# A change to a kernel

A Trainium2 kernel in raw Bass. Each change is traced through the code before it is run; then its result is given, and at the end why.

## The inputs

From the reference program:

~~~python
kernel_name = 'mk_gnn_ffn_d2_gnn_r8_5c246f'
~~~

The reference program's inputs, by name, type and shape:

~~~text
x: float32 [6250, 256]
src: int32 [206250]
dst: int32 [206250]
edge_weight: float32 [206250]
L0_gnn_W: float32 [256, 256]
L0_ffn_router_w1: float32 [256, 128]
L0_ffn_router_b1: float32 [128]
L0_ffn_router_w2: float32 [128, 6]
L0_ffn_router_b2: float32 [6]
L0_ffn_expert_w1: float32 [6, 256, 256]
L0_ffn_expert_b1: float32 [6, 256]
L0_ffn_expert_w2: float32 [6, 256, 256]
L0_ffn_expert_b2: float32 [6, 256]
L0_ffn_expert_w3: float32 [6, 256, 256]
L0_ffn_expert_b3: float32 [6, 256]
L1_gnn_W: float32 [2, 128, 256]
L1_gnn_b: float32 [2, 128]
L1_gnn_a: float32 [2, 256]
L1_ffn_gate_w: float32 [256, 16]
L1_ffn_gate_b: float32 [16]
L1_ffn_w1: float32 [16, 256, 512]
L1_ffn_b1: float32 [16, 512]
L1_ffn_w2: float32 [16, 512, 256]
L1_ffn_b2: float32 [16, 256]
L1_ffn_gamma: float32 [256]
L1_ffn_beta: float32 [256]
~~~

## The kernel

This version passes the check below. Parts that the changes do not touch are left out, as marked.

~~~python
from contextlib import ExitStack, contextmanager
import concourse.bass as bass
from concourse import mybir
ALU = mybir.AluOpType
ACT = mybir.ActivationFunctionType
AX = mybir.AxisListType
F32 = mybir.dt.float32
BF16 = mybir.dt.bfloat16
I32 = mybir.dt.int32
P = 128
EPS = 1e-5
SLOPE = 0.2
N, D, EDGES = 6250, 256, 206250
# ... lines 14 to 18 left out
CHUNK = 26
NCHUNK = LANE // CHUNK
BUCKETS = NT + 1
assert NCHUNK * CHUNK == LANE and NCHUNK % 2 == 0
GROUP = 256
GB = GROUP // P
RING = 8
# ... lines 26 to 31 left out
HD = D // 2
HW = HD + 1
# ... lines 34 to 64 left out
    def sem(name):
        own.append(nc.alloc_semaphore(name=name))
        return own[-1]
# ... lines 68 to 74 left out
def widen(ap, n):
    return ap.unsqueeze(2).to_broadcast([ap.shape[0], ap.shape[1], n])
def sort_and_project(nc, sem, bank, c, a, dram):
    with ExitStack() as ctx, stage(nc, sem) as (sem, pool_sem):
        sb = lambda n, s, d: ctx.enter_context(nc.sbuf_tensor(n, s, d))
        X, ident, tri, ones, iota = c["X"], c["ident"], c["tri"], c["ones"], c["iota"]
# ... lines 81 to 93 left out
        member = sb("member", [P, BUCKETS, CHUNK], F32)
        ranks = sb("ranks", [P, BUCKETS, CHUNK], F32)
        own = sb("own", [P, BUCKETS, CHUNK], F32)
        first_col = sb("first_col", [P, BUCKETS], F32)
        run = sb("run", [P, BUCKETS], F32)
# ... lines 99 to 153 left out
        psC = bank[1]
# ... lines 155 to 158 left out
        with nc.Block() as block:
            @block.sync
            def _(sp):
# ... lines 162 to 171 left out
                sp.dma_start(X[:, 0:NT - 1, :], a["x"][0:full, :].rearrange(
                    "(t p) d -> p t d", p=P)).then_inc(x_in, 16)
                sp.dma_start(X[0:LAST, NT - 1, :], a["x"][full:N, :]).then_inc(x_in, 16)
# ... lines 175 to 225 left out
            def _(dve):
                steps = Count()
                def link(ins):
                    ins.then_inc(dve_done, 1)
                    dve.wait_ge(dve_done, steps.next())
# ... lines 231 to 233 left out
                nc.vector.memset(X[:, NT - 1, :], 0.0).then_inc(pads_set, 1)
# ... lines 235 to 243 left out
                for b in range(BUCKETS):
                    link(nc.vector.tensor_scalar(hits[:, :], tile_h[:, :], float(b), None, ALU.is_equal,
# ... lines 246 to 250 left out
                link(nc.vector.tensor_scalar(groups_i[:, 0, :], psC[:, BUCKETS:2 * BUCKETS], float(GROUP - 1), None,
# ... lines 252 to 256 left out
                link(nc.vector.tensor_tensor_scan(group_end[:, :], ones[:, 0:BUCKETS], groups[:, :], 0.0,
                                                  ALU.mult, ALU.add))
                link(nc.vector.tensor_tensor(group_start[:, :], group_end[:, :], groups[:, :], ALU.subtract))
                link(nc.vector.memset(group_start[:, NT:NT + 1], float(NGROUP)))
                link(nc.vector.scalar_tensor_tensor(run[:, :], group_start[:, :], float(GROUP), psC[:, 0:BUCKETS],
                                                    ALU.mult, ALU.add))
                link(nc.vector.tensor_tensor(past[:, :, :], spread(group_end[:, 0:NT], NQ),
                                             widen(group_no[:, :], NT), ALU.is_le))
                link(nc.vector.tensor_reduce(tid_f[:, :], past[:, :, :], AX.X, ALU.add))
                nc.vector.tensor_scalar(tid_i[:, :], tid_f[:, :], float(NT - 1), None, ALU.min).then_inc(tid_ready, 1)
                def rank(t0, s, wait_slot):
                    link(nc.vector.tensor_tensor(member[:, :, :], bucket_iota[:, :, :],
                                                 spread(tile_f[:, bass.ds(t0, CHUNK)], BUCKETS), ALU.is_equal))
                    link(nc.vector.tensor_copy(first_col[:, :], member[:, :, 0]))
                    link(nc.vector.tensor_tensor(member[:, :, 0], member[:, :, 0], run[:, :], ALU.add))
                    link(nc.vector.tensor_tensor_scan(ranks[:, :, :].rearrange("p b t -> p (b t)"),
                                                      carry_mask[:, :, :].rearrange("p b t -> p (b t)"),
                                                      member[:, :, :].rearrange("p b t -> p (b t)"), 0.0,
                                                      ALU.mult, ALU.add))
                    link(nc.vector.tensor_copy(member[:, :, 0], first_col[:, :]))
                    nc.vector.tensor_copy(run[:, :], ranks[:, :, CHUNK - 1])
                    link(nc.vector.tensor_tensor(own[:, :, :], member[:, :, :], ranks[:, :, :], ALU.mult))
                    link(nc.vector.tensor_reduce(pos_f[:, :], own[:, :, :].rearrange("p b t -> p t b"), AX.X,
# ... lines 280 to 286 left out
                def step(i, first):
                    steps.enter(i, 2 * RANK_LINKS + 2 * 3 + 2, 0 if first else 1)
                    for s in range(2):
# ... lines 290 to 293 left out
                        link(nc.vector.bn_stats(stats[:, s, :], X[:, i * 2 + s, :]))
# ... lines 295 to 302 left out
                        nc.vector.tensor_scalar(xn[:, s, :], X[:, i * 2 + s, :], moments[:, s, 0:1],
                                                rstd[:, s:s + 1], ALU.subtract, ALU.mult).then_inc(xn_ready, 1)
# ... lines 305 to 310 left out
                link(nc.vector.bn_stats(stats[:, 0, :], X[:, t, :]))
# ... lines 312 to 317 left out
                nc.vector.tensor_scalar(xn[:, 0, :], X[:, t, :], moments[:, 0, 0:1],
                                        rstd[:, 0:1], ALU.subtract, ALU.mult).then_inc(xn_ready, 1)
# ... lines 320 to 352 left out
            def _(pe):
# ... lines 354 to 361 left out
                nc.tensor.matmul(psC[:, 0:BUCKETS], tri[:, :], lane_count[:, :], start=True, stop=True)
                nc.tensor.matmul(psC[:, BUCKETS:2 * BUCKETS], ones[:, :], lane_count[:, :], start=True,
# ... lines 364 to 385 left out
def gather_sum0(nc, sem, bank, c, dram):
    with ExitStack() as ctx, stage(nc, sem) as (sem, pool_sem):
        sb = lambda n, s, d: ctx.enter_context(nc.sbuf_tensor(n, s, d))
        X, iota, tid = c["X"], c["iota"], c["tid"]
        rec = sb("b_rec", [P, RING, GB, REC], I32)
        rec_f = rec[:, :, :, :].bitcast(F32)
        rows = sb("b_rows", [P, RING, GB, D], F32)
# ... lines 393 to 397 left out
        added = sem("b_added")
        turn = sem("b_turn")
        LAG = 4
        with nc.Block() as block:
# ... lines 402 to 411 left out
            def _(pool):
                def gather(i, k, first):
                    pool.wait_ge(rec_in[k], i * 16 + 16)
                    pool.sem_inc(turn, 1)
                    for e in range(GB):
                        nc.gpsimd.indirect_dma_start(
                            rows[:, k, e, :], None, dram["table0"][:, :],
# ... lines 419 to 421 left out
            def _(dve):
                def build(i, k):
                    dve.wait_ge(rec_in[k], i * 16 + 16)
                    for e in range(GB):
                        last = nc.vector.tensor_scalar(spot[:, k, e, :], iota[:, :], rec_f[:, k, e, 0:1],
                                                       rec_f[:, k, e, 1:2], ALU.is_equal, ALU.mult)
                    last.then_inc(spot_ready, 1)
                def add(i, k, very_first=False):
                    dve.wait_ge(summed, i * RING + (k + 1))
                    if not very_first:
                        dve.wait_ge(added, i * RING + k)
                    dve.sem_inc(turn, 1)
                    t = dve.value_load(tid[0:1, bass.ds(i * RING + k, 1)], min_val=0, max_val=NT - 1)
                    nc.vector.tensor_tensor(X[:, bass.ds(t, 1), :].rearrange("p a d -> p (a d)"),
                                            X[:, bass.ds(t, 1), :].rearrange("p a d -> p (a d)"),
                                            bank[k % RING][:, 0:D], ALU.add).then_inc(added, 1)
# ... lines 438 to 445 left out
            def _(pe):
                def total(i, k, first):
                    pe.wait_ge(spot_ready, i * RING + (k + 1))
                    if not first:
                        pe.wait_ge(added, i * RING + (k + 1 - RING))
                    pe.wait_ge(rows_in[k], (i + 1) * (16 * GB))
                    for e in range(GB):
                        last = nc.tensor.matmul(bank[k][:, 0:D], spot[:, k, e, :], rows[:, k, e, :],
# ... lines 454 to 469 left out
LOT = 7
NLOT = NT // LOT
assert NLOT * LOT == NT
# ... lines 473 to 478 left out
def each_tile(engine, jobs):
# ... lines 480 to 488 left out
    with engine.Fori(peel, NLOT) as i:
        lot(i)
    for s in range(longest):
        for job, lag in jobs:
            if s < lag:
                job(NLOT, s - lag)
def norm_all(nc, dve, link, steps, turn, X, stats, moments, mr, var_ready, dev_ready):
    with dve.Fori(0, NLOT) as i:
        steps.enter(i, 3)
        for s in range(LOT):
            last = nc.vector.bn_stats(stats[:, s, :], X[:, i * LOT + s, :])
# ... lines 500 to 507 left out
    steps.leave(NLOT)
# ... lines 509 to 511 left out
def route(nc, sem, bank, c, a, dram, layer, m):
    E = m["E"]
    L = layer
    hidden = "router_w1" in m
    with ExitStack() as ctx, stage(nc, sem) as (sem, pool_sem):
        sb = lambda n, s, d: ctx.enter_context(nc.sbuf_tensor(f"r{L}_{n}", s, d))
        X, ident, tri, ones = c["X"], c["ident"], c["tri"], c["ones"]
# ... lines 519 to 534 left out
        member = sb("member", [P, E, 2 * NT], F32)
        ranks = sb("ranks", [P, E, 2 * NT], F32)
        carry_mask = sb("carry_mask", [P, E, 2 * NT], F32)
        run = sb("run", [P, 6, E], F32)
# ... lines 539 to 569 left out
        psC = bank[7]
        NW = 4 if hidden else 2
        H_LAG, LOGIT_LAG = 1, (3 if hidden else 2)
        with nc.Block() as block:
            @block.sync
            def _(sp):
# ... lines 576 to 584 left out
                with sp.Fori(0, NLOT) as i:
# ... lines 586 to 593 left out
                for s in range(LOT):
                    sp.wait_ge(xn_out[s], 16 * NLOT)
# ... lines 596 to 602 left out
            def _(dve):
                steps = Count()
                def link(ins):
                    ins.then_inc(dve_done, 1)
                    dve.wait_ge(dve_done, steps.next())
                norm_all(nc, dve, link, steps, turn, X, stats, moments, mr, var_ready, dev_ready)
                def norm(i, s):
# ... lines 610 to 612 left out
                    nc.vector.tensor_scalar(xn[:, s, :], X[:, i * LOT + s, :], mr[:, bass.ds(i * LOT + s, 1), 0],
                                            mr[:, bass.ds(i * LOT + s, 1), 1], ALU.subtract,
                                            ALU.mult).then_inc(xn_ready, 1)
                def logit(i, s):
                    dve.wait_ge(l_summed, i * LOT + (s + 1))
                    dve.sem_inc(turn, 1)
                    nc.vector.tensor_tensor(logits[:, bass.ds(i * LOT + s, 1), :].rearrange("p a e -> p (a e)"),
                                            psL[s % LOT % RH], b2[:, :], ALU.add).then_inc(l_ready, 1)
                dve.wait_ge(w_in, 16 * NW)
                each_tile(dve, [(norm, 0), (logit, LOGIT_LAG + 1)])
                dve.wait_ge(l_ready, NT)
                dve.wait_ge(consts_set, 2)
                v = logits
                if m["softmax"]:
                    link(nc.vector.tensor_reduce(top[:, 0, :], logits[:, :, :], AX.X, ALU.max))
                    nc.vector.tensor_tensor(tmp[:, :, :], logits[:, :, :], widen(top[:, 0, :], E),
                                            ALU.subtract).then_inc(exp_asked, 1)
                    dve.wait_ge(exp_ready, 1)
                    link(nc.vector.tensor_reduce(top[:, 0, :], tmp[:, :, :], AX.X, ALU.add))
                    link(nc.vector.reciprocal(top[:, 1, :], top[:, 0, :]))
                    link(nc.vector.tensor_tensor(logits[:, :, :], tmp[:, :, :], widen(top[:, 1, :], E), ALU.mult))
                for k in range(2):
                    link(nc.vector.tensor_reduce(top[:, k, :], v[:, :, :], AX.X, ALU.max))
                    link(nc.vector.tensor_tensor(tmp[:, :, :], v[:, :, :], widen(top[:, k, :], E), ALU.is_equal))
                    link(nc.vector.tensor_tensor(tmp[:, :, :], tmp[:, :, :], eno[:, :, :], ALU.mult))
                    link(nc.vector.tensor_reduce(top[:, 2, :], tmp[:, :, :], AX.X, ALU.min))
                    link(nc.vector.tensor_tensor(hot[k][:, :, :], eno[:, :, :], widen(top[:, 2, :], E), ALU.is_equal))
                    if k == 0:
                        link(nc.vector.scalar_tensor_tensor(v[:, :, :], hot[0][:, :, :], -3.0e38, v[:, :, :],
                                                            ALU.mult, ALU.add))
                nc.vector.tensor_tensor(top[:, 2, :], top[:, 1, :], top[:, 0, :], ALU.subtract).then_inc(exp_asked, 1)
                dve.wait_ge(exp_ready, 2 if m["softmax"] else 1)
                link(nc.vector.tensor_scalar(top[:, 3, :], top[:, 2, :], 1.0, None, ALU.add))
                link(nc.vector.reciprocal(gates[:, 0, :], top[:, 3, :]))
                link(nc.vector.tensor_tensor(gates[:, 1, :], gates[:, 0, :], top[:, 2, :], ALU.mult))
                link(nc.vector.tensor_tensor(tmp[:, :, :], hot[0][:, :, :], widen(gates[:, 0, :], E), ALU.mult))
                link(nc.vector.tensor_tensor(gates_by[:, :, :], hot[1][:, :, :], widen(gates[:, 1, :], E), ALU.mult))
                link(nc.vector.tensor_tensor(gates_by[:, :, :], gates_by[:, :, :], tmp[:, :, :], ALU.add))
                for k in range(2):
                    link(nc.vector.tensor_copy(member[:, :, k * NT:(k + 1) * NT],
                                               hot[k][:, :, :].rearrange("p t e -> p e t")))
                link(nc.vector.tensor_reduce(run[:, 0, :], member[:, :, :], AX.X, ALU.add))
                dve.sem_inc(counted, 1)
                link(nc.vector.memset(carry_mask[:, :, :], 1.0))
                link(nc.vector.memset(carry_mask[:, :, 0], 0.0))
                dve.wait_ge(summed, 1)
                link(nc.vector.tensor_scalar(blocks_i[:, 0, :], psC[:, E:2 * E], float(P - 1), None, ALU.add))
                link(nc.vector.tensor_scalar(blocks_i[:, 1, :], blocks_i[:, 0, :], 7, None, ALU.arith_shift_right))
# ... lines 661 to 667 stand in the diff
                link(nc.vector.tensor_copy(run[:, 5, :], member[:, :, 0]))
                link(nc.vector.tensor_tensor(member[:, :, 0], member[:, :, 0], run[:, 4, :], ALU.add))
                link(nc.vector.tensor_tensor_scan(ranks[:, :, :].rearrange("p e t -> p (e t)"),
                                                  carry_mask[:, :, :].rearrange("p e t -> p (e t)"),
                                                  member[:, :, :].rearrange("p e t -> p (e t)"), 0.0,
# ... lines 673 to 679 stand in the diff
            @block.scalar
            def _(act):
                act.dma_start(m["W0"][:, :, :, :], a[m["w"][0]].rearrange("e (k p) f -> p e k f", p=P)
                              ).then_inc(W0_in, 16)
                act.wait_ge(var_ready, 1)
                nc.scalar.activation(mr[:, :, 1], mr[:, :, 1], ACT.Sqrt).then_inc(dev_ready, 1)
                if hidden:
                    act.wait_ge(w_in, 16 * NW)
                def turned(i, s):
                    act.wait_ge(x_turned, i * LOT + (s + 1))
                    after(act, h_summed if hidden else l_summed, i * LOT + (s + 1 - LOT))
                    nc.scalar.activation(xT[:, s, :, :], psT[s % RT], ACT.Copy).then_inc(xT_ready, 1)
                def relu(i, s):
                    q = s % LOT
                    act.wait_ge(h_summed, i * LOT + (s + 1))
                    after(act, l_summed, i * LOT + (s + 1 - LOT))
                    nc.scalar.activation(rh[:, q, :], psH[q % RH], ACT.Relu, bias=b1[:, 0:1]).then_inc(rh_ready, 1)
                each_tile(act, [(turned, 0)] + [(relu, H_LAG)] * hidden)
                for n in range(2 if m["softmax"] else 1):
                    act.wait_ge(exp_asked, n + 1)
                    t = tmp[:, :, :] if n == 0 and m["softmax"] else top[:, 2, :]
                    nc.scalar.activation(t, t, ACT.Exp).then_inc(exp_ready, 1)
                act.wait_ge(W0_in, 16)
            @block.tensor
            def _(pe):
                pe.wait_ge(w_in, 16 * NW)
                def bank_free(sm, i, s, ring):
                    after(pe, sm, i * LOT + (s + 1 - s % LOT + before(s % LOT, ring)))
                def turn_x(i, s):
                    pe.wait_ge(xn_ready, i * LOT + (s + 1))
                    bank_free(xT_ready, i, s, RT)
                    for k in range(KD):
                        last = nc.tensor.transpose(psT[s % RT][:, k, :], xn[:, s, k * P:(k + 1) * P], ident[:, :])
                    last.then_inc(x_turned, 1)
                def sum_h(i, s):
                    q = s % LOT
                    pe.wait_ge(xT_ready, i * LOT + (s + 1))
                    bank_free(rh_ready, i, s, RH)
                    for k in range(KD):
                        last = nc.tensor.matmul(psH[q % RH], w1[:, k, :], xT[:, q, k, :], start=(k == 0),
                                                stop=(k == KD - 1))
                    last.then_inc(h_summed, 1)
                def sum_l(i, s):
                    q = s % LOT
# ... lines 724 to 735 left out
                nc.tensor.matmul(psC[:, 0:E], tri[:, :], run[:, 0, :], start=True, stop=True)
                nc.tensor.matmul(psC[:, E:2 * E], ones[:, :], run[:, 0, :], start=True,
                                 stop=True).then_inc(summed, 1)
def experts(nc, sem, bank, c, a, dram, layer, m):
    E, widths = m["E"], m["widths"]
    NL = len(widths) - 1
# ... lines 742 to 744 left out
    with ExitStack() as ctx, stage(nc, sem) as (sem, pool_sem):
# ... lines 746 to 774 left out
        psB = [psZ[n] for n in range(NL - 1)]
# ... lines 776 to 781 left out
        assert len(WPARTS) < NLOT
        with nc.Block() as block:
            @block.sync
            def _(sp):
                for n in range(NL - 1):
                    sp.dma_start(brow[n][:, :], a[m["b"][n]].rearrange("e (k p) -> (e k) p", p=P)).then_inc(b_in, 16)
                with sp.Fori(0, NLOT) as i:
# ... lines 789 to 810 left out
            def _(pool):
                with pool.Fori(0, NLOT) as i:
# ... lines 813 to 819 left out
                for s in range(LOT):
                    pool.wait_ge(sent[s], 32 * NLOT)
                pool.sem_inc(all_sent, 1)
            @block.vector
            def _(dve):
# ... lines 825 to 832 left out
                peeled(dve, NLOT, places)
# ... lines 834 to 842 left out
            def _(act):
# ... lines 844 to 847 left out
                for n in range(NL - 1):
                    act.wait_ge(b_turned, n + 1)
                    nc.scalar.activation(B[n][:, :, :].rearrange("p e k -> p (e k)"), psB[n][:, 0:NB[n]],
# ... lines 851 to 871 left out
            def _(pe):
                pe.wait_ge(b_in, 16 * (NL - 1))
                for n in range(NL - 1):
                    nc.tensor.transpose(psB[n][:, 0:NB[n]], brow[n][:, :],
# ... lines 876 to 917 left out
def combine(nc, sem, bank, c, a, dram, layer, m, out=None):
    E = m["E"]
    L = layer
    final = out is not None
    with ExitStack() as ctx, stage(nc, sem) as (sem, pool_sem):
        sb = lambda n, s, d: ctx.enter_context(nc.sbuf_tensor(f"c{L}_{n}", s, d))
        X, ident, ones = c["X"], c["ident"], c["ones"]
        gates, gates_by, pos = m["gates"], m["gates_by"], m["pos"]
        pos_ring = sb("pos_ring", [P, LOT, 2], I32)
        yr = sb("yr", [P, LOT, 2, D], F32)
# ... lines 928 to 930 left out
        diag = sb("diag", [P, LOT, 2, P], F32)
# ... lines 932 to 945 left out
        added = sem(f"c{L}_added")
# ... lines 947 to 949 left out
        inv_ready = sem(f"c{L}_inv_ready")
        turn = sem(f"c{L}_turn")
        psG = bank[0]
        psB = [bank[1 + r][:, 0:D] for r in range(2)]
        if final:
# ... lines 955 to 963 left out
        else:
            WIDE = ROW1 + 2
            W = sb("W", [HD, 2, D], F32)
            arow = sb("arow", [4, HD], F32)
            aT = sb("aT", [HD, 4], F32)
            brow = sb("brow", [2, HD], F32)
            bT = sb("bT", [HD, 2], F32)
# ... lines 971 to 997 left out
        NW = 3 if final else 6
        def whole(i, s):
            return X[:, bass.ds(i * LOT + s, 1), :].rearrange("p a d -> p (a d)")
        def normed(i, s):
            return w[:, s % LOT, :] if final else whole(i, s)
        with nc.Block() as block:
            @block.sync
            def _(sp):
                sp.dma_start(bl[:, :], a[m["b_last"]]).then_inc(w_in, 16)
                if final:
# ... lines 1008 to 1010 left out
                    def load(i, s):
                        after(sp, added, i * LOT + (s + 1 - LOT))
                        sp.dma_start(y[:, s, :], tile_rows(dram["xn"], i * LOT + s)).then_inc(xn_in[s], 16)
                    def store(i, s):
                        sp.wait_ge(tile_done, i * LOT + (s + 1))
                        t = i * LOT + s
                        if isinstance(t, int) and t == NT - 1:
                            sp.dma_start(out[t * P:N, :], X[0:LAST, t, :]).then_inc(stored, 16)
# ... lines 1019 to 1022 left out
                else:
# ... lines 1024 to 1027 left out
                    for h in range(2):
                        sp.dma_start(bias[0:1, h * HW:h * HW + HD], a["L1_gnn_b"][h:h + 1, :]).then_inc(w_in, 16)
# ... lines 1030 to 1038 left out
                    for s in range(LOT):
                        sp.wait_ge(row_out[s], 32 * NLOT)
            @block.gpsimd
            def _(pool):
                with pool.Fori(0, NLOT) as i:
                    for s in range(LOT):
                        pool.wait_ge(pos_ready, i * LOT + (s + 1))
                        pool.sem_inc(turn, 1)
                        for k in range(2):
                            nc.gpsimd.indirect_dma_start(
                                yr[:, s, k, :], None, dram["made"][:, :],
                                bass.IndirectOffsetOnAxis(pos_ring[:, s, k:k + 1], 0)).then_inc(rows_in[s], 16)
            @block.vector
            def _(dve):
# ... lines 1053 to 1059 left out
                if not final:
# ... lines 1061 to 1076 left out
                    for h in range(2):
                        dve.wait_ge(w_turned, h + 1)
                        nc.vector.tensor_copy(WX[:, :, h * HW:h * HW + HD], psX[:, 0:D].rearrange(
# ... lines 1080 to 1085 left out
                def add(i, s):
                    q = s % LOT
                    dve.wait_ge(summed, i * LOT + (s + 1))
                    dve.sem_inc(turn, 1)
                    place(i, s + LOT)
                    if final:
                        dve.wait_ge(xn_in[q], (i + s // LOT) * 16 + 16)
                        after(dve, scaled, i * LOT + (s + 1 - LOT))
                    dve.sem_inc(turn, 1)
                    nc.vector.tensor_tensor(normed(i, s), psB[q % 2], y[:, q, :] if final else whole(i, s),
                                            ALU.add).then_inc(added, 1)
                def take_stats(i, s):
                    dve.wait_ge(added, i * LOT + (s + 1))
                    dve.sem_inc(turn, 1)
                    nc.vector.bn_stats(stats[:, s % LOT, :], normed(i, s)).then_inc(stats_ready, 1)
                def aggregate(i, s):
                    dve.wait_ge(stats_ready, i * LOT + (s + 1))
                    dve.sem_inc(turn, 1)
                    nc.vector.bn_aggr(moments[:, s % LOT, :], stats[:, s % LOT, :]).then_inc(var_ready, 1)
                def invert(i, s):
                    q = s % LOT
                    dve.wait_ge(dev_ready, i * LOT + (s + 1))
                    nc.vector.reciprocal(rstd[:, q:q + 1], dev[:, q:q + 1]).then_inc(inv_ready, 1)
                def norm(i, s):
                    q = s % LOT
                    dve.wait_ge(inv_ready, i * LOT + (s + 1))
                    after(dve, x_turned, i * LOT + (s + 1 - LOT))
                    dve.sem_inc(turn, 1)
                    nc.vector.tensor_scalar(xn[:, q, :], whole(i, s), moments[:, q, 0:1], rstd[:, q:q + 1],
                                            ALU.subtract, ALU.mult).then_inc(xn_ready, 1)
                def center(i, s):
                    q = s % LOT
                    nc.vector.scalar_tensor_tensor(w[:, q, :], w[:, q, :], moments[:, q, 0:1], gamma[:, :],
                                                   ALU.subtract, ALU.mult).then_inc(centered, 1)
                def scale(i, s):
                    q = s % LOT
                    dve.wait_ge(inv_ready, i * LOT + (s + 1))
                    dve.wait_ge(centered, i * LOT + (s + 1))
                    dve.sem_inc(turn, 1)
                    nc.vector.scalar_tensor_tensor(whole(i, s), w[:, q, :], rstd[:, q:q + 1], whole(i, s),
                                                   ALU.mult, ALU.add).then_inc(scaled, 1)
                def shift(i, s):
                    dve.wait_ge(scaled, i * LOT + (s + 1))
                    dve.sem_inc(turn, 1)
                    nc.vector.tensor_tensor(whole(i, s), whole(i, s), beta[:, :], ALU.add).then_inc(tile_done, 1)
                def rows(i, s):
                    q = s % LOT
# ... lines 1133 to 1139 stand in the diff
                act.wait_ge(eps_set, 1)
                def gates_of(i, s):
                    after(act, turned, i * LOT + (s + 1 - LOT))
                    act.sem_inc(turn, 1)
                    nc.scalar.activation(gs[:, s, :], gates_by[:, bass.ds(i * LOT + s, 1), :].rearrange(
                        "p a e -> p (a e)"), ACT.Copy).then_inc(gs_ready, 1)
                def spread_gates(i, s):
                    after(act, summed, i * LOT + (s + 1 - LOT))
                    act.sem_inc(turn, 1)
                    for k in range(2):
                        last = nc.scalar.activation(diag[:, s % LOT, k, :], ident[:, :], ACT.Copy,
                                                    scale=gates[:, k, bass.ds(i * LOT + s, 1)])
                    last.then_inc(diag_ready, 1)
                def gates_turned(i, s):
                    act.wait_ge(turned, i * LOT + (s + 1))
                    after(act, summed, i * LOT + (s + 1 - LOT))
                    nc.scalar.activation(gT[:, s % LOT, :], psG[0:E, 0:P], ACT.Copy).then_inc(gT_ready, 1)
                def root(i, s):
                    q = s % LOT
                    act.wait_ge(var_ready, i * LOT + (s + 1))
                    after(act, inv_ready, i * LOT + (s + 1 - LOT))
                    nc.scalar.activation(dev[:, q:q + 1], moments[:, q, 1:2], ACT.Sqrt,
                                         bias=eps[:, 0:1]).then_inc(dev_ready, 1)
                def x_copied(i, s):
                    act.wait_ge(x_turned, i * LOT + (s + 1))
                    after(act, projected, i * LOT + (s + 1 - LOT))
                    nc.scalar.activation(xT[:, s % LOT, :, :], psT[s % LOT % 2], ACT.Copy).then_inc(xT_ready, 1)
                def source_scores(i, s):
                    act.wait_ge(s_turned, i * LOT + (s + 1))
                    nc.scalar.activation(ss[:, s % LOT, :], psS, ACT.Copy).then_inc(ss_ready, 1)
                ends = [(root, 6)] if final else [(source_scores, 15), (x_copied, 11), (root, 7)]
                each_tile(act, ends + [(spread_gates, 2), (gates_turned, 2), (gates_of, 0)])
            @block.tensor
            def _(pe):
                pe.wait_ge(w_in, 16 * NW)
                if not final:
                    nc.tensor.transpose(psX[:, 0:4], arow[:, :], ident[0:4, 0:4]).then_inc(a_turned, 1)
                    pe.wait_ge(a_ready, 1)
                    nc.tensor.transpose(psX[:, 0:2], brow[:, :], ident[0:2, 0:2]).then_inc(b_turned, 1)
                    pe.wait_ge(a_ready, 2)
                    for h in range(2):
                        if h:
                            pe.wait_ge(w_ready, h)
                        nc.tensor.matmul(psX[0:1, 0:2], bT[:, h:h + 1], aT[:, 2 * h:2 * h + 2], start=True, stop=True)
                        for k in range(KD):
                            last = nc.tensor.matmul(psX[:, 16 * (k + 1):16 * (k + 1) + 2], W[:, h, k * P:(k + 1) * P],
                                                    aT[:, 2 * h:2 * h + 2], start=True, stop=True)
                        last.then_inc(ab_summed, 1)
                    for h in range(2):
                        pe.wait_ge(w_ready, 2 + h)
                        for k in range(KD):
                            last = nc.tensor.transpose(psX[:, k * P:(k + 1) * P], W[:, h, k * P:(k + 1) * P],
                                                       ident[:, :])
                        last.then_inc(w_turned, 1)
                    nc.tensor.matmul(psR[0], ones[0:1, :], bias[0:1, :], start=True, stop=True).then_inc(ab_summed, 1)
                    pe.wait_ge(w_ready, 5)
                def bank_free(sm, i, s, ring):
                    after(pe, sm, i * LOT + (s + 1 - s % LOT + before(s % LOT, ring)))
                def turn_gates(i, s):
                    pe.wait_ge(gs_ready, i * LOT + (s + 1))
                    bank_free(gT_ready, i, s, 1)
                    nc.tensor.transpose(psG[0:E, 0:P], gs[:, s % LOT, :], ident[:, :]).then_inc(turned, 1)
                def total(i, s):
                    q = s % LOT
                    pe.wait_ge(gT_ready, i * LOT + (s + 1))
                    bank_free(added, i, s, 2)
                    nc.tensor.matmul(psB[q % 2], gT[:, q, :], bl[:, :], start=True, stop=False)
# ... lines 1207 to 1213 stand in the diff
                    pe.wait_ge(xn_ready, i * LOT + (s + 1))
                    bank_free(xT_ready, i, s, 2)
                    for k in range(KD):
                        last = nc.tensor.transpose(psT[q % 2][:, k, :], xn[:, q, k * P:(k + 1) * P], ident[:, :])
                    last.then_inc(x_turned, 1)
                def project(i, s):
                    q = s % LOT
                    pe.wait_ge(xT_ready, i * LOT + (s + 1))
                    bank_free(row_ready, i, s, 2)
                    for k in range(KD):
                        last = nc.tensor.matmul(psR[q % 2], xT[:, q, k, :], WX[:, k, :], start=(k == 0),
                                                stop=(k == KD - 1))
                    last.then_inc(projected, 1)
                def turn_scores(i, s):
                    pe.wait_ge(row_ready, i * LOT + (s + 1))
                    bank_free(ss_ready, i, s, 1)
                    nc.tensor.transpose(psS, row[:, s % LOT, ROW1:WIDE], ident[:, :]).then_inc(s_turned, 1)
                ends = [] if final else [(turn_scores, 14), (project, 12), (turn_x, 10)]
                each_tile(pe, ends + [(total, 3), (turn_gates, 1)])
def gather_heads(nc, sem, bank, c, dram, acc):
    with ExitStack() as ctx, stage(nc, sem) as (sem, pool_sem):
        sb = lambda n, s, d: ctx.enter_context(nc.sbuf_tensor(f"g_{n}", s, d))
        iota, tid = c["iota"], c["tid"]
        rec = sb("rec", [P, RING, GB, REC], I32)
        rec_f = rec[:, :, :, :].bitcast(F32)
        rows = sb("rows", [P, RING, GB, ROW1], F32)
        spot = sb("spot", [P, RING, GB, P], F32)
        scaled = sb("scaled", [P, RING, GB, 2, P], F32)
        ss = sb("ss", [P, RING, 2, P], F32)
        picked = sb("picked", [P, GB, 2, P], F32)
        own = sb("own", [P, RING, GB, 2], F32)
        score = sb("score", [P, RING, GB, 2], F32)
        leaky = sb("leaky", [P, RING, GB, 2], F32)
        e_ = sb("e", [P, RING, GB, 2], F32)
        last_rows = sb("last_rows", [P, 1], F32)
        rec_in = [sem(f"g_rec_in{k}") for k in range(RING)]
        ss_in = [sem(f"g_ss_in{k}") for k in range(RING)]
        rows_in = [pool_sem(f"g_rows_in{k}") for k in range(RING)]
        pad_set = sem("g_pad_set")
        acc_set = sem("g_acc_set")
        spot_ready = sem("g_spot_ready")
        own_ready = sem("g_own_ready")
        score_ready = sem("g_score_ready")
        leaky_ready = sem("g_leaky_ready")
# ... lines 1258 to 1260 left out
        added = sem("g_added")
        turn = sem("g_turn")
        SCORE_LAG, ADD_LAG = 2, 5
        with nc.Block() as block:
# ... lines 1265 to 1278 left out
            def _(pool):
# ... lines 1280 to 1283 left out
                def gather(i, k, first):
                    pool.wait_ge(rec_in[k], i * 16 + 16)
                    pool.sem_inc(turn, 1)
                    for e in range(GB):
                        nc.gpsimd.indirect_dma_start(
                            rows[:, k, e, :], None, dram["table1"][:, :],
# ... lines 1290 to 1292 left out
            def _(dve):
# ... lines 1294 to 1296 left out
                for h in range(2):
                    nc.vector.tensor_copy(acc[:, NT - 1, h * HW + HD:h * HW + HW],
# ... lines 1299 to 1306 left out
                def pick(i, k, very_first):
# ... lines 1308 to 1310 left out
                    for e in range(GB):
                        for h in range(2):
                            last = nc.vector.scalar_tensor_tensor(picked[:, e, h, :], iota[:, :],
                                                                  rec_f[:, k, e, 0:1], ss[:, k, h, :], ALU.is_equal,
                                                                  ALU.mult, accum_out=own[:, k, e, h:h + 1])
                    last.then_inc(own_ready, 1)
                def rate(i, k):
# ... lines 1318 to 1320 left out
                    nc.vector.tensor_tensor(score[:, q, :, :], own[:, q, :, :],
                                            rows[:, q, :, ROW1 - 2:ROW1], ALU.add).then_inc(score_ready, 1)
                def leak(i, k):
                    q = k % RING
                    dve.wait_ge(score_ready, i * RING + (k + 1))
                    nc.vector.scalar_tensor_tensor(leaky[:, q, :, :], score[:, q, :, :], SLOPE, score[:, q, :, :],
                                                   ALU.mult, ALU.max).then_inc(leaky_ready, 1)
                def add(i, k, very_first=False):
                    dve.wait_ge(summed, i * RING + (k + 1))
                    if not very_first:
                        dve.wait_ge(added, i * RING + k)
# ... lines 1332 to 1334 left out
                    nc.vector.tensor_tensor(at, at, bank[k % RING][:, 0:2 * HW], ALU.add).then_inc(added, 1)
# ... lines 1336 to 1342 left out
                        leak(i, k - SCORE_LAG)
                    if not first or k >= ADD_LAG:
                        add(i, k - ADD_LAG, first and k == ADD_LAG)
                each_group(dve, step)
                done = NGROUP % RING
                for k in range(done - SCORE_LAG, done):
                    rate(NGROUP // RING, k)
                    leak(NGROUP // RING, k)
                for k in range(done - ADD_LAG, done):
                    add(NGROUP // RING, k)
            @block.scalar
            def _(act):
                def scale(i, k, first):
                    act.wait_ge(leaky_ready, i * RING + (k + 1))
                    nc.scalar.activation(e_[:, k, :, :], leaky[:, k, :, :], ACT.Exp, scale=-1.0).then_inc(e_ready, 1)
                    act.wait_ge(e_ready, i * RING + (k + 1))
                    act.wait_ge(spot_ready, i * RING + (k + 1))
                    for e in range(GB):
                        for h in range(2):
                            last = nc.scalar.activation(scaled[:, k, e, h, :], spot[:, k, e, :], ACT.Copy,
                                                        scale=e_[:, k, e, h:h + 1])
                    last.then_inc(scaled_ready, 1)
                each_group(act, scale)
            @block.tensor
            def _(pe):
                def total(i, k, first):
                    pe.wait_ge(scaled_ready, i * RING + (k + 1))
                    if not first:
                        pe.wait_ge(added, i * RING + (k + 1 - RING))
                    pe.wait_ge(rows_in[k], (i + 1) * (16 * GB))
                    for e in range(GB):
                        for h in range(2):
                            last = nc.tensor.matmul(bank[k][:, h * HW:(h + 1) * HW], scaled[:, k, e, h, :],
                                                    rows[:, k, e, h * HW:(h + 1) * HW], start=(e == 0 and h == 0),
                                                    stop=(e == GB - 1), skip_group_check=True)
                    last.then_inc(summed, 1)
                each_group(pe, total)
def finish_heads(nc, sem, c, acc):
    with ExitStack() as ctx, stage(nc, sem) as (sem, pool_sem):
        sb = lambda n, s, d: ctx.enter_context(nc.sbuf_tensor(f"f_{n}", s, d))
        X = c["X"]
        by_head = acc[:, :, :].rearrange("p t (h w) -> p t h w", h=2)
        inv = sb("inv", [P, NT, 2], F32)
        mean = sb("mean", [P, 2, LOT, 2, HD], F32)
# ... lines 1387 to 1403 stand in the diff
                    nc.vector.scalar_tensor_tensor(r, e, 1.0, r, ALU.min, ALU.add).then_inc(grown, 1)
                    dve.wait_ge(grown, i + 1)
                    xs = X[:, i * LOT:(i + 1) * LOT, :].rearrange("p t d -> p (t d)")
                    nc.vector.scalar_tensor_tensor(xs, r, -1.0, xs, ALU.add, ALU.add).then_inc(added, 1)
            @block.scalar
            def _(act):
                act.wait_ge(inv_ready, 1)
                for i in range(NLOT):
# ... lines 1412 to 1423 stand in the diff
                    nc.scalar.activation(flat(mean[:, s, :, :, :]), flat(mean[:, s, :, :, :]),
                                         ACT.Relu).then_inc(relu_ready, 1)
def build(nc, a, out):
    with ExitStack() as ctx:
        def sb(name, shape, dt):
            return ctx.enter_context(nc.sbuf_tensor(name, shape, dt))
        def sem(name):
            return ctx.enter_context(nc.semaphore(name))
        bank = [ctx.enter_context(nc.psum_tensor(f"bank{b}", [P, 512], F32)) for b in range(8)]
        dram = {
            "sorted_edges": nc.dram_tensor("sorted_edges", (FILLS * P * FILL, REC), I32).ap(),
            "table0": nc.dram_tensor("table0", (NT * P, D), F32).ap(),
            "table1": nc.dram_tensor("table1", (NT * P, ROW1), F32).ap(),
            "source_score": nc.dram_tensor("source_score", (NT, 2 * P), F32).ap(),
            "xn": nc.dram_tensor("dram_xn", (NT * P, D), F32).ap(),
            "sent": nc.dram_tensor("dram_sent", (BLOCKS_MAX * P, D), F32).ap(),
            "eid": nc.dram_tensor("dram_eid", (P,), I32).ap(),
            "group_tile": nc.dram_tensor("group_tile", (-(-NGROUP // P) * P,), I32).ap(),
        }
        c = {
            "X": sb("X", [P, NT, D], F32),
            "ident": sb("ident", [P, P], F32),
            "tri": sb("tri", [P, P], F32),
            "ones": sb("ones", [P, P], F32),
            "iota": sb("iota", [P, P], F32),
            "tid": sb("tid", [1, NGROUP], I32),
        }
        sort_and_project(nc, sem, bank, c, a, dram)
        gather_sum0(nc, sem, bank, c, dram)
        for layer in range(2):
            if layer == 1:
                with nc.sbuf_tensor("acc", [P, NT, 2 * HW], F32) as acc:
                    gather_heads(nc, sem, bank, c, dram, acc)
                    finish_heads(nc, sem, c, acc)
            with ExitStack() as inner:
                m = dict(MOE[layer])
                tensor = lambda n, s, d: inner.enter_context(nc.sbuf_tensor(f"m{layer}_{n}", s, d))
                dram["made"] = nc.dram_tensor(f"dram_made{layer}", (m["blocks"] * P, D), F32).ap()
                m["gates"] = tensor("gates", [P, 2, NT], F32)
                m["gates_by"] = tensor("gates_by", [P, NT, m["E"]], F32)
                m["pos"] = tensor("pos", [P, 2, NT + LOT], I32)
                m["eid"] = tensor("eid", [1, P], I32)
                m["W0"] = tensor("W0", [P, m["E"], D // P, m["widths"][1]], F32)
                route(nc, sem, bank, c, a, dram, layer, m)
                experts(nc, sem, bank, c, a, dram, layer, m)
# ... lines 1469 to 1488 left out
~~~

## The check

Each version is built for the chip and then run in the instruction-level simulator with its race detector on. The run must end, and the outputs must be finite and agree with the reference within bounds. A version can fail by a data race, a semaphore race, a deadlock, NaN or inf, wrong values, a read of memory that it has not written, or a refusal by the build. The simulator fills memory that was never written with NaN and refuses most reads of bytes that still belong to an earlier tile.

## Change 1, to the kernel above

~~~diff
--- before.py
+++ after.py
@@ -661,7 +661,8 @@
                 link(nc.vector.tensor_copy(run[:, 1, :], blocks_i[:, 1, :]))
                 link(nc.vector.tensor_tensor_scan(run[:, 2, :], ones[:, 0:E], run[:, 1, :], 0.0, ALU.mult, ALU.add))
                 link(nc.vector.tensor_tensor(run[:, 3, :], run[:, 2, :], run[:, 1, :], ALU.subtract))
-                link(nc.vector.scalar_tensor_tensor(run[:, 4, :], run[:, 3, :], float(P), psC[:, 0:E], ALU.mult, ALU.add))
+                link(nc.vector.scalar_tensor_tensor(run[:, 4, :], run[:, 3, :], float(P), psC[:, 0:E], ALU.mult,
+                                                    ALU.add))
                 link(nc.vector.tensor_scalar(past[:, :], run[:, 2, :], block_no[:, :], None, ALU.is_le))
                 link(nc.vector.tensor_reduce(eid_f[:, :], past[:, :], AX.X, ALU.add))
                 nc.vector.tensor_scalar(eid_i[:, :], eid_f[:, :], float(E - 1), None, ALU.min).then_inc(eid_ready, 1)
@@ -673,7 +674,8 @@
                                                   ALU.mult, ALU.add))
                 link(nc.vector.tensor_copy(member[:, :, 0], run[:, 5, :]))
                 link(nc.vector.tensor_tensor(member[:, :, :], member[:, :, :], ranks[:, :, :], ALU.mult))
-                link(nc.vector.tensor_reduce(ranks[:, 0, :], member[:, :, :].rearrange("p e t -> p t e"), AX.X, ALU.add))
+                link(nc.vector.tensor_reduce(ranks[:, 0, :], member[:, :, :].rearrange("p e t -> p t e"), AX.X,
+                                             ALU.add))
                 link(nc.vector.memset(pos[:, :, :], 0))
                 link(nc.vector.tensor_scalar(pos[:, :, 0:NT], ranks[:, 0, :].rearrange("p (k t) -> p k t", k=2), -1.0,
                                              None, ALU.add))
@@ -1133,7 +1135,10 @@
                     dve.wait_ge(projected, i * LOT + (s + 1))
                     after(dve, row_out[q], (i + s // LOT) * 32)
                     nc.vector.tensor_tensor(row[:, q, :], psR[q % 2], bias_rows[:, :], ALU.add).then_inc(row_ready, 1)
-                ends = [(shift, 9), (scale, 8), (invert, 7), (center, 7)] if final else [(rows, 13), (norm, 9), (invert, 8)]
+                if final:
+                    ends = [(shift, 9), (scale, 8), (invert, 7), (center, 7)]
+                else:
+                    ends = [(rows, 13), (norm, 9), (invert, 8)]
                 each_tile(dve, ends + [(aggregate, 6), (take_stats, 5), (add, 4)])
             @block.scalar
             def _(act):
@@ -1207,7 +1212,8 @@
                     pe.wait_ge(diag_ready, i * LOT + (s + 1))
                     pe.wait_ge(rows_in[q], (i + s // LOT) * 32 + 32)
                     for k in range(2):
-                        last = nc.tensor.matmul(psB[q % 2], diag[:, q, k, :], yr[:, q, k, :], start=False, stop=(k == 1))
+                        last = nc.tensor.matmul(psB[q % 2], diag[:, q, k, :], yr[:, q, k, :], start=False,
+                                                stop=(k == 1))
                     last.then_inc(summed, 1)
                 def turn_x(i, s):
                     q = s % LOT
@@ -1387,17 +1393,29 @@
         grown_exp = sb("grown_exp", [P, 2, LOT, 2, HD], F32)
         inv_ready = sem("f_inv_ready")
         mean_ready = sem("f_mean_ready")
+        dve_means = sem("f_dve_means")
         exp_ready = sem("f_exp_ready")
         relu_ready = sem("f_relu_ready")
         grown = sem("f_grown")
         added = sem("f_added")
+        DVE_TILES = 2
         def flat(t):
             return t.rearrange("p t h n -> p (t h n)")
         with nc.Block() as block:
             @block.vector
             def _(dve):
                 nc.vector.reciprocal(inv[:, :, :], by_head[:, :, :, HD]).then_inc(inv_ready, 1)
+                dve.wait_ge(inv_ready, 1)
+                def divide(i):
+                    if i >= 2:
+                        dve.wait_ge(added, i - 1)
+                    for t in range(LOT - DVE_TILES, LOT):
+                        nc.vector.tensor_tensor(mean[:, i % 2, t, :, :], by_head[:, i * LOT + t, :, 0:HD],
+                                                widen(inv[:, i * LOT + t, :], HD), ALU.mult).then_inc(dve_means, 1)
+                divide(0)
                 for i in range(NLOT):
+                    if i + 1 < NLOT:
+                        divide(i + 1)
                     s = i % 2
                     e, r = flat(grown_exp[:, s, :, :, :]), flat(mean[:, s, :, :, :])
                     dve.wait_ge(relu_ready, i + 1)
@@ -1412,12 +1430,13 @@
                     s = i % 2
                     if i >= 2:
                         act.wait_ge(added, i - 1)
-                    for t in range(LOT):
+                    for t in range(LOT - DVE_TILES):
                         for h in range(2):
                             last = nc.scalar.activation(mean[:, s, t, h, :], by_head[:, i * LOT + t, h, 0:HD], ACT.Copy,
                                                         scale=inv[:, i * LOT + t, h:h + 1])
                     last.then_inc(mean_ready, 1)
                     act.wait_ge(mean_ready, i + 1)
+                    act.wait_ge(dve_means, (i + 1) * DVE_TILES)
                     nc.scalar.activation(flat(grown_exp[:, s, :, :, :]), flat(mean[:, s, :, :, :]),
                                          ACT.Exp).then_inc(exp_ready, 1)
                     act.wait_ge(exp_ready, i + 1)
~~~

### Trace

1. The hunks, in the diff's order.
- Hunk 1 (`route`): the `run[:, 4, :]` call is wrapped over two lines.
- Hunk 2 (`route`): the `ranks[:, 0, :]` reduce is wrapped over two lines.
- Hunk 3 (`combine`, vector): the conditional expression for `ends` becomes an `if final:` / `else:`.
- Hunk 4 (`combine`, tensor): a matmul call is wrapped.
- Hunk 5 (`finish_heads`, vector): a new semaphore `dve_means`, `DVE_TILES = 2`, a wait on `inv_ready`, and a function `divide(i)` that writes tiles 5 and 6 of `mean[:, i % 2]`. It is called for lot 0 before the loop and for lot i + 1 at the head of trip i.
- Hunk 6 (`finish_heads`, scalar): the scaling loop covers tiles 0 to 4, and a wait on `dve_means` precedes the Exp.

2. Hunks 1, 2 and 4: do the wrapped calls keep their arguments? `ALU.mult, ALU.add`, `AX.X, ALU.add`, and `start=False, stop=(k == 1)` are each still there in the same order, and the parentheses balance (`link(` closes after the inner call). The instructions are unchanged.

3. Hunk 3: are the two lists the same as before? Final gives shift 9, scale 8, invert 7, center 7; otherwise rows 13, norm 9, invert 8. `ends` is a local of the vector function and is bound on both branches before `each_tile(dve, ends + ...)`. The emitted stream does not change.

4. Shapes in `divide`. `mean[:, i % 2, t, :, :]` comes from `[P, 2, LOT, 2, HD]`, so it is [128, 2, 128]. `by_head[:, i * LOT + t, :, 0:HD]` comes from `p t h w` with w = 129, so it is [128, 2, 128] with a head step of 129. `inv[:, i * LOT + t, :]` is [128, 2]; `widen` does `unsqueeze(2)` and broadcasts to `[ap.shape[0], ap.shape[1], n]`, which is [128, 2, 128] with a zero innermost step.

All three agree. All are F32 in SBUF and start at partition 0, so the hang that the Trainium skill's VectorE page describes for two SBUF inputs in different quadrants does not arise. Legal operands.

5. Indices. NLOT is NT // LOT and the assertion makes it exact. N = 6250 in tiles of 128 rows gives 49 tiles, so NLOT is 7. `divide` is called with 0, then 1 to 6 under `if i + 1 < NLOT`. At lot 6 the tiles are 42 + 5 = 47 and 42 + 6 = 48, inside NT. `range(LOT - DVE_TILES, LOT)` is 5, 6 and the scalar engine's `range(LOT - DVE_TILES)` is 0 to 4. Together they cover the seven tiles once each, so Exp and Relu over `flat(mean[:, s, ...])` meet no unwritten tile.

6. Could `divide(0)` read `inv` before it has landed? The Trainium skill's VectorE page warns that the pipeline drain does not make a same-engine read after write safe. The reciprocal carries `.then_inc(inv_ready, 1)`, and `dve.wait_ge(inv_ready, 1)` precedes the first `divide`. The scalar engine waits for the same value, and there is only one increment, so two waiters do no harm. That read is ordered by its own line.

7. `dve_means` counts. `divide(0)` makes it 2, `divide(1)` 4, and so on to 14 after `divide(6)`. The scalar engine waits `(i + 1) * DVE_TILES`: 2 at lot 0, 8 at lot 3, 14 at lot 6. Can lot 1's increments meet the wait of lot 0 early? Every increment is attached to a Vector instruction, the skill's PSUM page calls the VectorE queue strict FIFO, and attached updates fire on completion. So the value 2 is reached only by the two instructions of lot 0, and 2i + 2 only once lot i's second tile is done. With the increments in order like this, a value already past the target satisfies `wait_ge` harmlessly. No ambiguous increment is found.

8. Reuse of `mean` slots by Vector, by hand.
- `divide(0)` writes slot 0 and `divide(1)` slot 1; neither has an earlier user in this stage.
- Trip 0 of the loop then waits `relu_ready` 1, rewrites r in slot 0, waits `grown` 1, and adds into X with `added` becoming 1.
- Trip 1 begins with `divide(2)`, which waits `added` >= 1 and writes slot 0, tiles 5 and 6. Slot 0's users for lot 0, after the writes of `divide(0)` and of the scalar Copies, were: the scalar Exp (read), the scalar Relu (read and write), Vector's r update, and the final read into X. `added` 1 follows `grown` 1, which follows `relu_ready` 1, which follows the Exp through `act.wait_ge(exp_ready, i + 1)`. All four are finished.
- Middle, trip 3: `divide(4)` waits `added` >= 3, which trip 2 posts; slot 0 was last used by lot 2. Ordered.
- Last, trip 5: `divide(6)` waits `added` >= 5, posted by trip 4; slot 0 was used by lot 4. Trip 6 calls no `divide`.

9. Scalar against Vector inside one slot. At lot i the scalar engine writes tiles 0 to 4 while Vector may be writing tiles 5 and 6: disjoint bytes. The Exp reads all seven after `mean_ready` i + 1 and `dve_means` 2i + 2. The in-place Relu overwrites Vector's tiles, and comes after that same wait and after `exp_ready`. Vector's own later read of those tiles as r stands behind `dve.wait_ge(relu_ready, i + 1)`, so its RAW and WAW pairs are covered through the scalar engine. While the scalar engine works on slot i % 2, `divide(i + 1)` touches only the other slot.

10. Is there a cycle? Before waiting on `relu_ready` i + 1, Vector has issued `divide(i + 1)`, whose only wait is `added` >= i, already posted by trip i - 1. The scalar engine at lot i needs `added` >= i - 1 and `dve_means` 2i + 2, where `divide(i)` was issued one trip earlier. At lot 0 the latter comes from `divide(0)` before the loop; at lot 6, from trip 5. Neither engine waits on work queued behind its own block.

11. Values. The scalar Copy with `scale=inv[...]` gives accumulator times inverse; Vector's `ALU.mult` takes the same product in fp32, head by head through the broadcast. The pad rows of the last tile take their denominators from `last_rows`, whose setting lines are partly left out, but tile 48 reads the same `acc` and `inv` elements as before. Both engines only read `acc`. No new non-finite value arises.

12. `last` in the scalar loop is still bound, by tile 4, head 1, and posts `mean_ready` once per lot. No SBUF buffer is added, and one semaphore is. The body of `stage` is left out; `f_dve_means` is a new name made the same way as its neighbours, and its last wait at 14 takes every increment.

13. Weighing. No fault was found. The riskiest new access is Vector's early write of tiles 5 and 6 into a `mean` slot still in use two lots back; `dve.wait_ge(added, i - 1)` inside `divide` closes it, and `act.wait_ge(dve_means, (i + 1) * DVE_TILES)` closes the other direction. The version is expected to pass.

Verdict before the run: it passes the check (chance of passing: 95 in 100).

### Result

The version passed the check.

## Why change 1 passed

A near version failed with a semaphore race:

~~~text
SemaphoreRace: Activation (I-9011) waits for semaphore $101 f_mean_ready >= 3, which can be met by DVE (I-8950) (incremented it to 1), DVE (I-8951) (incremented it to 2), DVE (I-8952) (incremented it to 3) and also by DVE (I-8950) (incremented it to 1), DVE (I-8951) (incremented it to 2), Activation (I-9009) (incremented it to 5): on hardware the wait may pass after either.
~~~

From that version to this one (the hunks that bear on the fault; 4 others are left out):

~~~diff
--- before.py
+++ after.py
@@ -1388,4 +1394,5 @@
         inv_ready = sem("f_inv_ready")
         mean_ready = sem("f_mean_ready")
+        dve_means = sem("f_dve_means")
         exp_ready = sem("f_exp_ready")
         relu_ready = sem("f_relu_ready")
@@ -1405,5 +1412,5 @@
                     for t in range(LOT - DVE_TILES, LOT):
                         nc.vector.tensor_tensor(mean[:, i % 2, t, :, :], by_head[:, i * LOT + t, :, 0:HD],
-                                                widen(inv[:, i * LOT + t, :], HD), ALU.mult).then_inc(mean_ready, 1)
+                                                widen(inv[:, i * LOT + t, :], HD), ALU.mult).then_inc(dve_means, 1)
                 divide(0)
                 for i in range(NLOT):
@@ -1429,5 +1436,6 @@
                                                         scale=inv[:, i * LOT + t, h:h + 1])
                     last.then_inc(mean_ready, 1)
-                    act.wait_ge(mean_ready, (i + 1) * (1 + DVE_TILES))
+                    act.wait_ge(mean_ready, i + 1)
+                    act.wait_ge(dve_means, (i + 1) * DVE_TILES)
                     nc.scalar.activation(flat(grown_exp[:, s, :, :, :]), flat(mean[:, s, :, :, :]),
                                          ACT.Exp).then_inc(exp_ready, 1)
~~~

The easiest place to break was the hand-over of `mean` from two producers. Vector runs a lot ahead: `divide(i + 1)` is issued before the Exp of lot i need have started. The change gives each producer its own count. `act.wait_ge(mean_ready, i + 1)` can be met only by Activation's copies, and `act.wait_ge(dve_means, (i + 1) * DVE_TILES)` only by Vector's tiles, in their order.

The near version put both on `mean_ready` and waited for `(i + 1) * (1 + DVE_TILES)`, which is 3 at lot 0. The intended sum was two Vector increments plus one from Activation. But `divide(1)` has no `added` wait, so Vector can post four by itself. The message shows it: I-8950, I-8951 and I-8952 reach 3 with no Activation increment, while the other set that meets the wait is I-8950, I-8951 and I-9009. I-8952 is likely the first tile of `divide(1)`. The wait then proves nothing about Activation's own tiles 0 to 4. The rule that a wait must not be met with the help of an increment that it did not count, unless that increment is ordered after the wait or after the counted ones, comes from the check and its message.

On a chip (not run) the Exp could read tiles whose writes have not landed; the Trainium skill's VectorE page measures stale same-engine reads, a ScalarE case included.

Slot reuse is held by `dve.wait_ge(added, i - 1)`.

The trace in hindsight. Step 7 decided it: `dve_means` is raised only by Vector instructions, so 2, 8 and 14 at lots 0, 3 and 6 each mean that the lot's second tile is done; recounted, this holds. Step 8 recounts too: `divide(2)` waits for `added` 1, `divide(4)` for 3, `divide(6)` for 5, each posted at the end of the trip that used the slot's previous lot (trips 0, 2 and 4). Step 12 correctly gives `mean_ready` one increment per lot, the other half of the protection, though the trace did not spell out what a shared count would do. The pass agrees with steps 8 to 10 on races and deadlock in the simulator. Steps 11 and 12 named left-out lines, for the pad rows and `stage`, without resting the verdict on them.

To carry over. When work is split between two engines and one of them runs a lot ahead, check whether a summed count on one semaphore can be reached by the early engine alone; here one semaphore per producing engine kept each wait unambiguous.
